# A change to a kernel

A Trainium2 kernel in raw Bass. Each change is traced through the code before it is run; then its result is given, and at the end why.

## The inputs

From the reference program:

~~~python
kernel_name = 'mk_flamingo_gated_d2_seqx_r4_b286a4'
~~~

The reference program's inputs, by name, type and shape:

~~~text
x: float32 [4, 1024, 256]
ctx_1024: float32 [4, 77, 256]
mask_BxS_ff1: float32 [4, 1024]
mask_BxS2_ik0: int32 [4, 77]
g_xattn: float32 [2]
g_ffn: float32 [2]
L0_xattn_Ws: float32 [256, 256]
L0_xattn_W: float32 [256, 256]
L0_xattn_w: float32 [256, 1]
L0_xattn_b: float32 [1, 256]
L0_xattn_Wcw: float32 [1, 256]
L0_xattn_bcw: float32 [1]
L0_xattn_Wcb: float32 [1, 256]
L0_xattn_bcb: float32 [1]
L0_ffn_W: float32 [256, 256]
L0_ffn_b: float32 [256]
L0_ffn_lora_down: float32 [4, 100]
L0_ffn_lora_up: float32 [50, 4]
L0_ffn_down_aux: float32 [100, 256]
L0_ffn_up_aux: float32 [256, 50]
L1_xattn_Wq: float32 [256, 256]
L1_xattn_bq: float32 [256]
L1_xattn_Wk: float32 [256, 256]
L1_xattn_bk: float32 [256]
L1_xattn_Wv: float32 [256, 256]
L1_xattn_bv: float32 [256]
L1_xattn_Wo: float32 [256, 256]
L1_xattn_bo: float32 [256]
L1_ffn_router_w: float32 [16, 256]
L1_ffn_bias: float32 [16]
L1_ffn_gate_w: float32 [16, 256, 256]
L1_ffn_up_w: float32 [16, 256, 256]
L1_ffn_down_w: float32 [16, 256, 256]
L1_ffn_sh_gate_w: float32 [256, 512]
L1_ffn_sh_up_w: float32 [256, 512]
L1_ffn_sh_down_w: float32 [512, 256]
~~~

## The kernel

This version passes the check below. Parts that the changes do not touch are left out, as marked.

~~~python
from contextlib import ExitStack
from dataclasses import dataclass
import numpy as np
import concourse.bass as bass
from concourse import mybir
F32 = mybir.dt.float32
F16 = mybir.dt.float16
I32 = mybir.dt.int32
ALU = mybir.AluOpType
ACT = mybir.ActivationFunctionType
AX = mybir.AxisListType.X
P = 128
D = 256
KC = D // P
B, S, TXT = 4, 1024, 77
TOK = 512
NT = TOK // P
STEPS = B * S // TOK
HALVES = S // TOK
HEADS, DH = 16, 16
HC = P // DH
PAIRS = HC * TXT
PH = PAIRS // 2
PCH = -(-PAIRS // P)
ROWS = [min(P, PAIRS - P * k) for k in range(PCH)]
GRP = -(-TXT // 4)
SL = 4 * GRP
E, NG, EPG, TOPG, TOPK = 16, 4, 4, 2, 4
EX = E + 2
NEG = -1e30
SCALE = 2.5
EPS = 1e-5
HRING = 3
SETS = 2 * GRP
SLOTS = 3 * EX
SOFT, FILM, KV, KVN, X1, LN2, LN2T, LIN, LN3, LN3T, QPROJ, PEAK, PEAKT, SCORES, PV, OT, WO, LN4, LN4T, ROUTE = (
    1, 4, 6, 5, 8, 9, 12, 14, 15, 18, 20, 22, 30, (31, 36), (35, 41), 42, 44, 45, 48, 50)
PEAK_SLOTS = [PEAK + u for u in range(NT * KC)]
SCORE_SLOTS = [first + k // 2 for first in SCORES for k in range(PCH)]
ROUTE_SLOTS = [ROUTE, ROUTE + 2, ROUTE + 3]
CHOOSE = 3
NORM1, NORM1T, FEAT, COPY = 0, 3, 5, 6
PRELUDE = [48, 49, 51, 53, 53]
PRELUDE0 = [42, 43, 45, 47, 53]
PHASES = [NORM1, NORM1 + 1, NORM1T, FEAT, COPY]
BUSY = (LN2T, LN3T, QPROJ, SCORES[0], SCORES[0] + 1, SCORES[0] + 2, SCORES[1], SCORES[1] + 1, OT, LN4T, PRELUDE[2])
# ... lines 47 to 50 left out
    def __init__(self, t):
        self.t, self.half = t, t % HALVES
    def at(self, per, k):
        return self.t * per + k
    def batch_at(self, per, k):
        return self.t // HALVES * per + k
    def batch(self):
        return self.t // HALVES
GROUPS = STEPS // 2
CHUNKS = 2 * NT
BLOCKS = 48
NPAIR = BLOCKS // 2
ROWS_G = BLOCKS * P
WORDS = NPAIR
PLACE = 4
XS = 47
SCATTER = 5
XGRING = 3
COMB = 5
LAST = STEPS + 2
FINAL = 12
SILU, PROD, HIGH, LOW, DOWN, ADD, KEEP, STORE = 1, 2, 4, 5, 8, 9, 11, 12
BEHIND = 2
ADD_LAG = 9
ROWS_RING = 8
# ... lines 76 to 94 left out
    def routed(s, u, g):
        p = nxt[g]
        nxt[g] += 1
        units.append(Unit(len(units), s * SLOTS + 3 * u, True, g=g, pair=p, r=g * NPAIR + p))
# ... lines 99 to 134 left out
UNITS = plan()
START = {v.at: v for v in UNITS}
OF_R = {v.r: v for v in UNITS if v.routed}
OF_S = {(v.tile, v.e, v.f): v for v in UNITS if not v.routed}
ENTRIES = [(v, b) for v in UNITS for b in range(len(v.entries))]
def began(T, lag):
    return START.get(T - lag)
def hid_free(v):
    return v.y_ps[1] if v.y_ps else UNITS[v.n + 1].y_ps[1]
def entry_free(n):
    v, b = ENTRIES[n]
    return v.y_ps[b] if v.routed else v.y_ps[1]
def group_stored(g):
    return [max(v.stored for v in UNITS if v.routed and v.g <= g and v.n % 4 == n) for n in range(4)]
def tanh_slots(st):
    return TANH_SLOTS1 if st.t == 1 else TANH_SLOTS
def on_dve(last, st):
    return st.t <= last
def preludes(i, sc):
    if sc is None or sc.t == STEPS - 1:
        return []
    slots = PRELUDE if sc.t else PRELUDE0
    return [(phase, Tile(sc.t + 1)) for phase, at in zip(PHASES, slots) if at == i]
class Chain:
    def __init__(self, eng, sem):
        self.eng, self.sem, self.n = eng, sem, 0
    def link(self, ins):
        ins.then_inc(self.sem, 1)
        self.n += 1
        self.eng.wait_ge(self.sem, self.n)
def build(nc, a, out):
    ctx = ExitStack()
    with ctx:
        ctx.enter_context(nc.allow_non_contiguous_dma(reason="small vectors and matrices, once"))
        def sb(name, shape, dt=F32):
            return ctx.enter_context(nc.sbuf_tensor(name, shape, dt))
        def sem(name):
            return ctx.enter_context(nc.semaphore(name))
        gate_hi, gate_lo, up_hi, up_lo = (sb(n, [P, EX, KC, D], F16) for n in
                                          ("gate_hi", "gate_lo", "up_hi", "up_lo"))
        down_dram = nc.dram_tensor("down_split", [EX, P, 2 * KC * D], F16, kind="Internal").ap()
        xs_dram = [nc.dram_tensor(f"xs_rows{n}", [ROWS_G, 2 * D], F16, kind="Internal").ap() for n in range(2)]
        y_dram = [nc.dram_tensor(f"y_rows{n}", [ROWS_G, D], F32, kind="Internal").ap() for n in range(GROUPS)]
        x_part = nc.dram_tensor("x_part", [STEPS, P, NT * D], F32, kind="Internal").ap()
        down = sb("down", [P, 4, 2, KC, D], F16)
        w_dram = nc.dram_tensor("w_split", [4, P, 2 * KC * D], F16, kind="Internal").ap()
# ... lines 181 to 216 left out
        peak = sb("peak", [P, NT, 32])
        peakT = sb("peakT", [P, TOK], F16)
        inv = sb("inv", [P, KC, NT, HC])
        smax, sden, snum = sb("smax", [P, NT]), sb("sden", [P, NT]), sb("snum", [P, 2, NT])
# ... lines 221 to 230 left out
        before = sb("before", [P, P], F16)
# ... lines 232 to 288 left out
        RING = len(stage)
        wq_tmp, wo_tmp = (t[:, :, :].rearrange("p k t -> p (k t)").rearrange("p (h k d) -> p h k d", h=2, k=KC) for t in (qT_hi, qT_lo))
        psF = ctx.enter_context(nc.psum_tensor("psF", [P, 3, 512], F32))
        psE = ctx.enter_context(nc.psum_tensor("psE", [P, 3, 512], F32))
        psY = ctx.enter_context(nc.psum_tensor("psY", [P, 2, 512], F32))
        RHO = 2
        consts = sem("consts")
        x_loaded = [sem("x_loaded0"), sem("x_loaded1")]
        xscan_loaded = sem("xscan_loaded")
# ... lines 298 to 305 left out
        slots_ready, ids_ready, scattered = sem("slots_ready"), sem("ids_ready"), sem("scattered")
        zero_filled = sem("zero_filled")
        xg_loaded = [sem(f"xg_loaded{n}") for n in range(XGRING)]
        y_stored = [sem(f"y_stored{n}") for n in range(4)]
# ... lines 310 to 351 left out
        def w256(w):
            return w.rearrange("(k p) n -> p k n", p=P)
        def expert(e, what):
            if e < E:
                return w256(a[f"L1_ffn_{what}_w"][e])
            s = e - E
            if what == "down":
                return w256(a["L1_ffn_sh_down_w"][s * D:(s + 1) * D, :])
            return w256(a[f"L1_ffn_sh_{what}_w"][:, s * D:(s + 1) * D])
        staged = [(e, what) for e in range(EX) for what in ("gate", "up", "down")]
        def run(prelude, slot):
            if prelude:
                for phase in PHASES:
                    prelude(phase, Tile(0))
            for s in range(LAST + 1):
                for i in range(SLOTS):
                    slot(i, s, Tile(s) if s < STEPS else None, Tile(s - 1) if 0 < s <= STEPS else None)
            for i in range(FINAL):
                slot(i, LAST + 1, None, None)
        def place_due(i, s):
            g = (s - 3) // 2
            return g if i == PLACE and s % 2 and 0 <= g < GROUPS else None
        def chunk_due(i, s, lag):
            g, c = (s - 6) // 2, (i - lag) // COMB
            due = s % 2 == 0 and 0 <= g < GROUPS - 1 and i >= lag and (i - lag) % COMB == 0 and c < CHUNKS
            return (g, c, g * CHUNKS + c) if due else None
        def gathers_before(n):
            return TOPK * (n // ROWS_RING - 1)
        def add_lag(s):
            return COMB - 2 if s == 6 else ADD_LAG
        def kv_stage(i, sc, st):
            if st is None:
                return (sc, i - KV0) if sc and sc.t == 0 else (None, 0)
            return (st, i - KV) if st.half == 0 and st.t else (None, 0)
        def kv_parts(n):
            if n < 4:
                c, cut = n // 2, slice(n % 2 * PH, (n % 2 + 1) * PH)
                return K_lo[:, c, cut], K_hi[:, c, cut], kv32[:, n % 2, 0:PH]
            m, rows = n - 4, ROWS[n - 4]
            return (V_lo[0:rows, m], V_hi[0:rows, m, :, 0:P],
                    kv32[0:rows, n % 2, 0:D].rearrange("p (c d) -> p c d", c=KC))
        block = ctx.enter_context(nc.Block())
        @block.sync
        def _(sp):
            def load_x(st):
                if st.t >= 2:
                    sp.wait_ge(part_stored[st.half], st.batch_at(16, 0))
                sp.dma_start(x[:, st.half], xv[st.t]).then_inc(x_loaded[st.half], 16)
            def load_scan(st):
                if st.t:
                    sp.wait_ge(xn_scan, st.at(1, 0))
                if st.t == STEPS - 1:
                    sp.wait_ge(added, CHUNKS)
                sp.dma_start(xscan[:, :, :], xv[st.t]).then_inc(xscan_loaded, 16)
# ... lines 406 to 413 left out
                sp.dma_start(dst, w256(a[name])).then_inc(small_loaded[n], 16)
            for n, name in enumerate(("Wcw", "Wcb")):
                sp.dma_start(wc_cols[:, n, :], a[f"L0_xattn_{name}"].rearrange("o (k p) -> p (o k)", p=P)).then_inc(wc_loaded, 16)
            for n, name in enumerate(("bcw", "bcb")):
                sp.dma_start(bc_row[:, n:n + 1], a[f"L0_xattn_{name}"].partition_broadcast(P)).then_inc(wc_loaded, 16)
            sp.dma_start(mask_int, a["mask_BxS2_ik0"].partition_broadcast(P)).then_inc(wc_loaded, 16)
            sp.dma_start(up_rows, a["L0_ffn_up_aux"].rearrange("(c p) u -> p c u", p=P)).then_inc(lora_loaded, 16)
            sp.dma_start(lora_dT[0:100], a["L0_ffn_lora_down"].rearrange("r d -> d r")).then_inc(lora_loaded, 16)
            sp.dma_start(lora_uT[0:4], a["L0_ffn_lora_up"].rearrange("u r -> r u")).then_inc(lora_loaded, 16)
            sp.dma_start(down_aux[0:100], a["L0_ffn_down_aux"]).then_inc(lora_loaded, 16)
            sp.dma_start(rw_rows[0:E], a["L1_ffn_router_w"].rearrange("e (k p) -> e k p", k=KC)).then_inc(lora_loaded, 16)
            for n, name in enumerate(("g_xattn", "g_ffn")):
                sp.dma_start(gains[:, 2 * n:2 * n + 2], a[name].partition_broadcast(P)).then_inc(rows_loaded, 16)
            for dst, name in ((bq, "L1_xattn_bq"), (bk, "L1_xattn_bk")):
                sp.dma_start(dst[:, :], a[name].rearrange("(k p) -> p k", p=P)).then_inc(rows_loaded, 16)
            for dst, name in ((b1_row, "L0_ffn_b"), (bo_row, "L1_xattn_bo"), (bv_row, "L1_xattn_bv"), (rbias, "L1_ffn_bias")):
                sp.dma_start(dst[:, :], a[name].partition_broadcast(P)).then_inc(rows_loaded, 16)
            load_scan(Tile(1))
            sp.wait_ge(setup_pe, 2)
            load_x(Tile(0))
            load_x(Tile(1))
            for n in range(len(staged) + RING):
                if n >= RING:
                    sp.wait_ge(split_done, n - RING + 1)
                    e, what = staged[n - RING]
                    if what == "down":
                        sp.dma_start(down_dram[e], hid[:, e % 4].rearrange("p a t -> p (a t)")).then_inc(down_stored[e % 4], 16)
                if n == RING + 14:
                    sp.wait_ge(setup_dve, 6)
                    for m, src in enumerate((w_lin[:, :, :, :], wo_tmp, wq_tmp, w_scan[:, :, :, :])):
                        sp.dma_start(w_dram[m], src.rearrange("p h k d -> p (h k d)")).then_inc(w_stored, 16)
                if n < len(staged):
                    e, what = staged[n]
                    sp.dma_start(stage[n % RING].rearrange("p (k d) -> p k d", k=KC), expert(e, what)).then_inc(stage_loaded[n % RING], 16)
            for n in range(4):
                sp.wait_ge(down_stored[n], 16 * len(range(n, EX, 4)))
            sp.wait_ge(consts, 11)
            zeros = peakT[2 * 32:P, :].unsqueeze(1)
            for rows in xs_dram:
                sp.dma_start(rows.rearrange("(n p) c -> p n c", p=P // 2),
                             zeros.to_broadcast([P // 2, ROWS_G // (P // 2), 2 * D])).then_inc(zero_filled, 16)
            def load_w(dst, m, loaded):
                sp.dma_start(dst[:, :, :, :].rearrange("p h k d -> p (h k d)"), w_dram[m]).then_inc(loaded, 16)
            def slot(i, s, sc, st):
                T = s * SLOTS + i
                if st and i == 2:
                    if st.t == 0:
                        sp.wait_ge(w_stored, 64)
                    sp.wait_ge(feat_ps, min(s + 1, STEPS))
                    load_w(w_scan, 2, w_scan_loaded)
                    if st.t:
                        sp.wait_ge(wo_ps, st.at(2, 0))
                        load_w(w_lin, 0, w_lin_loaded)
                if st and i == 18:
                    sp.wait_ge(lin_ps, st.at(2, 2))
                    load_w(w_lin, 1, w_lin_loaded)
                if st and i == 26 and s <= STEPS - 2:
                    sp.wait_ge(q_ps, st.at(2, 2))
                    load_w(w_scan, 3, w_scan_loaded)
                v = began(T, -6)
                if v and v.routed:
                    if v.pair == 0:
                        sp.wait_ge(scattered, 16 * CHUNKS * TOPK * (v.g + 1))
                    if v.r >= XGRING:
                        sp.wait_ge(up_ps, OF_R[v.r - XGRING].n + 1)
                    sp.dma_start_transpose(xg[:, v.r % XGRING], xs_dram[v.g % 2][v.pair * 2 * P:(v.pair + 1) * 2 * P, :]).then_inc(
                        xg_loaded[v.r % XGRING], 16)
                v = began(T, 3)
                if v and v.entries:
                    if v.routed:
                        if v.pair == 0:
                            sp.wait_ge(ids_ready, v.g + 1)
                        word = sp.value_load(ids[0:1, v.g % 2, v.pair:v.pair + 1])
                    for b, n in enumerate(v.entries):
                        if n >= 4:
                            sp.wait_ge(y_ps, entry_free(n - 4))
                        dst = down[:, n % 4].rearrange("p a b c -> p (a b c)")
# ... lines 491 to 497 left out
                if v and v.routed:
                    sp.wait_ge(y_used, v.y_used[0])
                    rows = y_dram[v.g][v.pair * 2 * P:(v.pair + 1) * 2 * P, :].rearrange("(b p) d -> p b d", p=P)
                    sp.dma_start(rows, y_out[v.n % 4].rearrange("p (b d) -> p b d", b=2)).then_inc(y_stored[v.n % 4], 16)
                if sc and 1 <= sc.t < STEPS - 1 and i == (44 if sc.t == STEPS - 2 else 3):
                    load_scan(Tile(s + 1))
# ... lines 504 to 529 left out
        def _(pool):
# ... lines 531 to 533 left out
            pool.affine_select(out=ident[:, :], in_=ident[:, :], compare_op=ALU.not_equal, fill=1.0,
                               base=0, pattern=[[-1, P]], channel_multiplier=1).then_inc(consts, 1)
            cn.link(pool.memset(wslide[:, :, :], 0.0))
            pool.wait_ge(text_loaded, 64)
            for k in range(KC):
                last = pool.tensor_tensor(wslide[:, k, 31:32], wslide[:, k, 31:32], wcol[:, k:k + 1], ALU.add)
            last.then_inc(consts, 1)
            cn.link(pool.memset(head_mask[:, :, :], 1.0))
            cn.link(pool.affine_select(out=head_mask[:, :, :], in_=head_mask[:, :, :], compare_op=ALU.is_ge, fill=0.0,
                                       base=0, pattern=[[-DH, HC], [0, TXT]], channel_multiplier=1))
            pool.affine_select(out=head_mask[:, :, :], in_=head_mask[:, :, :], compare_op=ALU.is_ge, fill=0.0,
                               base=DH - 1, pattern=[[DH, HC], [0, TXT]], channel_multiplier=-1).then_inc(consts, 1)
            cn.link(pool.memset(pair_mask[:, :, :, :], 1.0))
            cn.link(pool.affine_select(out=pair_mask[:, :, :, :], in_=pair_mask[:, :, :, :], compare_op=ALU.is_ge, fill=0.0,
                                       base=0, pattern=[[P, PCH], [-TXT, HC], [0, DH]], channel_multiplier=1))
            pool.affine_select(out=pair_mask[:, :, :, :], in_=pair_mask[:, :, :, :], compare_op=ALU.is_ge, fill=0.0,
                               base=TXT - 1, pattern=[[-P, PCH], [TXT, HC], [0, DH]], channel_multiplier=-1).then_inc(consts, 1)
            cn.link(pool.memset(head_sel[:, :, :, :], 0.0))
            pool.affine_select(out=head_sel[:, :, :, :], in_=head_sel[:, :, :, :], compare_op=ALU.not_equal, fill=1.0,
                               base=0, pattern=[[-HC, KC], [-1, HC], [0, TXT]], channel_multiplier=1).then_inc(consts, 1)
            cn.link(pool.memset(lower[:, :, :], 1.0))
            pool.affine_select(out=lower[:, :, :], in_=lower[:, :, :], compare_op=ALU.is_ge, fill=0.0,
                               base=-1, pattern=[[1, E], [-1, E]], channel_multiplier=0).then_inc(consts, 1)
            last = pool.tensor_copy(V_hi[:, :, :, P:P + HC], pair_mask[:, :, :, 0].unsqueeze(2).to_broadcast([P, PCH, KC, HC]))
            last.then_inc(consts, 1)
            pool.memset(peak[:, :, :], 0.0).then_inc(consts, 1)
            pool.memset(peakT[:, :], 0.0).then_inc(consts, 1)
            cn.link(pool.memset(ones[:, :], 1.0))
            pool.affine_select(out=before[:, :], in_=ones[:, :], compare_op=ALU.is_ge, fill=0.0,
                               base=-1, pattern=[[1, P]], channel_multiplier=-1).then_inc(consts, 1)
            pool.iota(iota[:, :], [[1, BLOCKS]], base=0, channel_multiplier=0,
                      allow_small_or_imprecise_dtypes=True).then_inc(consts, 1)
            def gather(n):
                g, c = n // CHUNKS, n % CHUNKS
                if n >= 2 * ROWS_RING:
                    pool.wait_ge(added, n - ROWS_RING + 1)
                dst = rows_ring[n % ROWS_RING] if g else xscan
                for k in range(TOPK):
                    pool.indirect_dma_start(dst[:, k], None, y_dram[g],
                                            bass.IndirectOffsetOnAxis(ap=slot_i[:, g % 2, c, k:k + 1], axis=0)).then_inc(
                        rows_got[n % ROWS_RING] if g else gathered, 16)
            def slot(i, s, sc, st):
                T = s * SLOTS + i
                if 2 <= s < STEPS + 2 and i == 0:
                    ex = Tile(s - 2)
                    low = lower[:, :, :].unsqueeze(1).to_broadcast([P, NT, E, E])
                    pool.wait_ge(compared, ex.at(1, 1))
                    rk.link(pool.tensor_tensor(rank_b, rank_b, low, ALU.mult))
                    pool.tensor_tensor(rank_a, rank_a, rank_b, ALU.add).then_inc(ranked, 1)
                v = began(T, LOW)
                if v:
                    n = v.n % 4
                    pool.wait_ge(ghi_done, v.n + 1)
                    pool.tensor_tensor(hid_lo[:, n], tile[:, v.n % 2], hid_hi[:, n], ALU.subtract).then_inc(glo_done, 1)
                if st and i == XS:
                    mine = xs[:, st.half]
                    pool.wait_ge(xn_ready, st.at(3, 3))
                    if st.t >= 2:
                        pool.wait_ge(scattered, 16 * CHUNKS * TOPK * (st.t // 2))
                    pool.tensor_copy(mine[:, :, 0:D], xn[:, :, :]).then_inc(xs_hi, 1)
                    pool.wait_ge(xs_hi, st.at(1, 1))
                    pool.tensor_tensor(mine[:, :, D:2 * D], xn[:, :, :], mine[:, :, 0:D], ALU.subtract).then_inc(xs_done, 1)
                g = (s - 3) // 2
                if s % 2 and 0 <= g < GROUPS and SCATTER <= i < SCATTER + 16:
                    if i == SCATTER:
                        pool.wait_ge(xs_done, 2 * g + 2)
                        pool.wait_ge(slots_ready, g + 1)
                        if g < 2:
                            pool.wait_ge(zero_filled, 32)
                        else:
                            for v in [OF_R[(g - 1) * NPAIR - 1 - m] for m in range(XGRING)]:
                                pool.wait_ge(xg_loaded[v.r % XGRING], 16 * (v.r // XGRING + 1))
                    for n in range(2 * (i - SCATTER), 2 * (i - SCATTER) + 2):
                        c, k = n // TOPK, n % TOPK
                        pool.indirect_dma_start(xs_dram[g % 2], bass.IndirectOffsetOnAxis(ap=slot_i[:, g % 2, c, k:k + 1], axis=0),
                                                xs[:, c // NT, c % NT], None).then_inc(scattered, 16)
                due = chunk_due(i, s, 0)
                if due:
                    g, c, n = due
                    if c == 0:
                        for m, count in enumerate(group_stored(g)):
                            pool.wait_ge(y_stored[m], count)
                        if s < STEPS:
                            pool.wait_ge(xn_scan, s + 1)
                        else:
                            pool.wait_ge(rho_part, STEPS * SETS)
                    if g == 0 and n:
                        pool.wait_ge(added, n)
                    gather(n)
                kst, k0 = kv_stage(i, sc, st)
                if kst and 0 <= k0 < KVN:
                    for n in range(2 * k0, min(2 * (k0 + 1), 9)):
                        pool.wait_ge(kv_hi, kst.batch_at(9, n + 1))
                        lo, hi, src = kv_parts(n)
                        pool.tensor_tensor(lo, src, hi, ALU.subtract).then_inc(kv_lo, 1)
                if st is None:
                    return
                for m in range(2 * PCH):
                    if i == SCORE_SLOTS[m] + 1:
                        k, rows = m % PCH, ROWS[m % PCH]
                        pool.wait_ge(p_hi_ready, st.at(2 * PCH, m + 1))
                        pool.tensor_tensor(p_lo[0:rows, k], p32[0:rows, m % 2], p_hi[0:rows, k], ALU.subtract).then_inc(p_lo_ready, 1)
            run(None, slot)
            for m, count in enumerate(group_stored(GROUPS - 1)):
                pool.wait_ge(y_stored[m], count)
            for c in range(CHUNKS):
                gather((GROUPS - 1) * CHUNKS + c)
        @block.tensor
        def _(pe):
            def product(out_, terms):
                for n, (lh, ll, rh, rl) in enumerate(terms):
                    pe.matmul(out_, lh, rh, start=n == 0, stop=False)
                    pe.matmul(out_, lh, rl, start=False, stop=False)
                    last = pe.matmul(out_, ll, rh, start=False, stop=n == len(terms) - 1)
                return last
            def turn(out_, in_, rows=P):
                return pe.transpose(out_, in_, ident[0:rows, 0:rows])
            pe.wait_ge(consts, 1)
            pe.wait_ge(text_loaded, 64)
            for b in range(B):
# ... lines 654 to 656 left out
            def setup(part):
# ... lines 658 to 664 left out
                if part == 1:
                    pe.wait_ge(wc_loaded, 80)
                    for n in range(2):
                        for k in range(KC):
                            last = pe.matmul(psE[:, n, 0:B * TXT], wc_cols[:, n, k:k + 1].to_broadcast([P, P]), ctxT[:, k, :],
                                             start=k == 0, stop=k == KC - 1)
                    last.then_inc(setup_pe, 1)
# ... lines 672 to 693 left out
            def routed_product(out_, w_hi, w_lo, e, f, v, b):
                mine = slice(b * P, (b + 1) * P)
                n = v.r % XGRING
                return product(out_, [(w_hi[:, bass.ds(e, 1), k, f * P:(f + 1) * P].rearrange("p o d -> p (o d)"),
                                       w_lo[:, bass.ds(e, 1), k, f * P:(f + 1) * P].rearrange("p o d -> p (o d)"),
                                       xg[:, n, k, mine], xg[:, n, KC + k, mine]) for k in range(KC)])
            def gate_up(v, bank, w_hi, w_lo):
                if v.routed:
                    for b in range(2):
                        for f in range(2):
                            cols = slice((2 * b + f) * P, (2 * b + f + 1) * P)
                            last = routed_product(psE[:, bank, cols], w_hi, w_lo, owners[v.n][b], f, v, b)
                    return last
                return product(psE[:, bank], [(w_hi[:, v.e, k, v.f * P:(v.f + 1) * P], w_lo[:, v.e, k, v.f * P:(v.f + 1) * P],
                                               eT_hi[:, k], eT_lo[:, k]) for k in range(KC)])
            def addresses(v):
                if v.pair == 0:
                    pe.wait_ge(ids_ready, v.g + 1)
                word = pe.value_load(ids[0:1, v.g % 2, v.pair:v.pair + 1])
                owners[v.n] = [pe.snap((word >> (4 * b)) & 15, min_val=0, max_val=E - 1) for b in range(2)]
                for e in owners[v.n]:
                    for c in range(2 * KC):
                        pe.lower_val((e * (KC * D) + c * P) * 2)
            def gate(v):
                if v.n == 0:
                    pe.wait_ge(split_done, len(staged))
                if v.n >= 2:
                    pe.wait_ge(g_done, v.n - 1)
                if v.routed:
                    pe.wait_ge(xg_loaded[v.r % XGRING], 16 * (v.r // XGRING + 1))
                else:
                    pe.wait_ge(lo_ready, Tile(v.tile).at(8, 8))
                gate_up(v, 2 * v.n % 3, gate_hi, gate_lo).then_inc(gate_ps, 1)
            def up(v):
                if v.n >= 1:
                    pe.wait_ge(silu_done, v.n)
                gate_up(v, (2 * v.n + 1) % 3, up_hi, up_lo).then_inc(up_ps, 1)
                owners.pop(v.n, None)
# ... lines 732 to 751 left out
            def positions():
                chosen = sel[:, :, :].rearrange("p c e -> p (c e)")
                width = CHUNKS * E
                pe.matmul(psF[:, 1, 0:width], before[:, :], chosen, start=True, stop=False)
                for c in range(1, CHUNKS):
                    pe.matmul(psF[:, 1, c * E:width], ones[:, :], chosen[:, 0:width - c * E], start=False, stop=c == CHUNKS - 1)
                for c in range(CHUNKS):
                    last = pe.matmul(psF[:, 1, width:width + E], ones[:, :], sel[:, c], start=c == 0, stop=c == CHUNKS - 1)
                return last
            def transpose_x(done):
                for c in range(KC):
                    for t in range(NT):
                        last = turn(psF[:, c, t * P:(t + 1) * P], xn[:, t, c * P:(c + 1) * P])
                    last.then_inc(done, 1)
            def rho_set(st, g, c):
                js = range(min(4, TXT - 4 * g))
                pe.wait_ge(h_ready, st.at(2 * TXT, 8 * g + (c + 1) * len(js)))
                for j in js:
                    last = pe.matmul(psF[32 * j:32 * j + 32, RHO, :], wslide[:, c, 31 - g:63 - g],
                                     tanh_tiles[:, st.at(SETS, 2 * g + c) % HRING, j],
                                     start=g == 0 and c == 0, stop=c == 1 and 4 * (g + 1) + j >= TXT)
                last.then_inc(rho_part, 1)
# ... lines 774 to 795 left out
            def scan(i, st):
                for s in range(SETS):
                    if i == tanh_slots(st)[s] + BEHIND:
                        if s == 0:
                            if st.t == 0:
                                pe.wait_ge(consts, 2)
                            else:
                                pe.wait_ge(rhoT_ready, st.at(1, 0))
                        rho_set(st, s // 2, s % 2)
            def slot(i, s, sc, st):
                T = s * SLOTS + i
# ... lines 807 to 830 left out
                if kst and 0 <= k0 < KVN:
# ... lines 832 to 840 left out
                    for n in range(2 * k0, min(2 * (k0 + 1), 9)):
# ... lines 842 to 848 left out
                        else:
                            m = n - 4
                            rows = ROWS[m]
                            last = product(psF[0:rows, n % 2, 0:D], [(flat_hi[:, k, m * P:m * P + rows],
                                                                      flat_lo[:, k, m * P:m * P + rows],
                                                                      Wvh[:, k, :], Wvl[:, k, :]) for k in range(KC)])
                        last.then_inc(kv_ps, 1)
# ... lines 856 to 910 left out
                for m in range(2 * PCH):
                    if i == SCORE_SLOTS[m]:
                        c, k, rows = m // PCH, m % PCH, ROWS[m % PCH]
                        if m == 0:
                            pe.wait_ge(peakT_ready, st.at(1, 1))
                        elif k == 0:
                            pe.wait_ge(o_ready, st.at(2, 1))
                        elif k >= 2:
                            pe.wait_ge(p_ready, st.at(2 * PCH, m - 1))
                        dst = psF[0:rows, k % 2]
                        cut = slice(k * P, k * P + rows)
                        pe.matmul(dst, K_hi[:, c, cut], qT_hi[:, c], start=True, stop=False)
                        pe.matmul(dst, K_hi[:, c, cut], qT_lo[:, c], start=False, stop=False)
                        pe.matmul(dst, K_lo[:, c, cut], qT_hi[:, c], start=False, stop=False)
                        pe.matmul(dst, head_sel[:, c].rearrange("p h t -> p (h t)")[:, cut], peakT[:, :],
                                  start=False, stop=True).then_inc(sc_ps, 1)
                if i in PV:
                    c = PV.index(i)
                    pe.wait_ge(p_lo_ready, st.at(2 * PCH, PCH * (c + 1)))
                    for t in range(NT):
                        cut, col = slice(t * P, (t + 1) * P), t % 2 * (P + HC)
                        for k in range(PCH):
                            rows = ROWS[k]
                            pe.matmul(psF[:, t // 2, col:col + P + HC], p_hi[0:rows, k, cut], V_hi[0:rows, k, c],
                                      start=k == 0, stop=False)
                            pe.matmul(psF[:, t // 2, col:col + P], p_hi[0:rows, k, cut], V_lo[0:rows, k, c],
                                      start=False, stop=False)
                            last = pe.matmul(psF[:, t // 2, col:col + P + HC], p_lo[0:rows, k, cut], V_hi[0:rows, k, c],
                                             start=False, stop=k == PCH - 1)
                    last.then_inc(pv_ps, 1)
# ... lines 941 to 957 left out
                    for t in range(NT):
                        last = product(psF[:, 0, t * E:(t + 1) * E],
                                       [(eT_hi[:, k, t * P:(t + 1) * P], eT_lo[:, k, t * P:(t + 1) * P],
                                         RWh[:, k, :], RWl[:, k, :]) for k in range(KC)])
                    last.then_inc(logit_ps, 1)
            run(prelude, slot)
        @block.scalar
        def _(act):
            def high_half(dst, ready, per, n, st, done, last=0):
                if on_dve(last, st):
                    return
                for c in range(KC):
                    act.wait_ge(ready, st.at(per, 2 * n + c + 1))
                    act.copy(dst[:, c], psF[:, c]).then_inc(done, 1)
            def prelude(j, st):
                if j == NORM1T:
                    high_half(xT_hi, xT_scan, 2, 0, st, hi_scan, last=2)
            def scan(i, st):
                for s in range(SETS):
                    if i == tanh_slots(st)[s]:
                        g, c = s // 2, s % 2
                        if s == 0:
                            act.wait_ge(feat_ready, st.at(1, 1))
                            if st.t == 0:
                                act.wait_ge(rows_loaded, 128)
                                act.activation(gains[:, :], gains[:, :], ACT.Tanh).then_inc(setup_act, 1)
                        js = range(min(4, TXT - 4 * g))
                        n = st.at(SETS, s)
                        if n >= HRING:
                            act.wait_ge(rho_part, n - HRING + 1)
                        for j in js:
                            col = st.batch() * TXT + 4 * g + j
                            act.activation(tanh_tiles[:, n % HRING, j], feat[:, c], ACT.Tanh,
                                           bias=text_bias[:, c, col:col + 1]).then_inc(h_ready, 1)
            def slot(i, s, sc, st):
                T = s * SLOTS + i
                if sc:
                    scan(i, sc)
                v = began(T, HIGH)
                if v:
                    n = v.n % 4
                    act.wait_ge(g_done, v.n + 1)
                    if v.n >= 4:
                        old = UNITS[v.n - 4]
                        if old.routed:
                            act.wait_ge(y_stored[n], old.stored)
                        else:
                            act.wait_ge(y_ps, hid_free(old))
                    else:
                        act.wait_ge(down_stored[n], 16 * len(range(n, EX, 4)))
                    act.copy(hid_hi[:, n], tile[:, v.n % 2]).then_inc(ghi_done, 1)
                v = began(T, SILU)
                if v:
                    act.wait_ge(gate_ps, v.n + 1)
                    if v.n >= 2:
                        act.wait_ge(glo_done, v.n - 1)
                    else:
                        act.wait_ge(split_done, len(staged))
                    act.activation(tile[:, v.n % 2], psE[:, 2 * v.n % 3], ACT.Silu).then_inc(silu_done, 1)
                for phase, nx in preludes(i, sc):
                    prelude(phase, nx)
                if st is None:
                    return
                if i == SOFT + 1:
                    act.wait_ge(sm_sub, st.at(1, 1))
                    act.activation(sm[:, 2], sm[:, 1], ACT.Exp).then_inc(sm_exp, 1)
                if i == FILM:
                    act.wait_ge(film_in, st.at(1, 1))
                    for n in range(2):
                        last = act.activation(film[:, n], film[:, n], ACT.Tanh, bias=bc_row[:, n:n + 1])
                    last.then_inc(film_ready, 1)
                if i == LN2T:
                    high_half(xT_hi, xT_ps, 8, 0, st, hi_ready)
# ... lines 1031 to 1036 left out
                if i == PEAKT:
                    act.wait_ge(peakT_ps, st.at(1, 1))
                    act.mul(peakT[0:32, :], psF[0:32, 0], -1.0).then_inc(peakT_ready, 1)
                for m in range(2 * PCH):
                    if i == SCORE_SLOTS[m]:
                        k, rows = m % PCH, ROWS[m % PCH]
                        act.wait_ge(sc_ps, st.at(2 * PCH, m + 1))
                        if m >= 2:
                            act.wait_ge(p_lo_ready, st.at(2 * PCH, m - 1))
                        act.activation(p32[0:rows, m % 2], psF[0:rows, k % 2], ACT.Exp).then_inc(p_ready, 1)
                if i == OT:
                    high_half(xT_hi, xT_ps, 8, 2, st, hi_ready)
# ... lines 1049 to 1058 left out
        def _(dve):
# ... lines 1060 to 1066 left out
            def split(ch, hi, lo, src):
                ch.link(dve.tensor_copy(hi, src))
                return dve.tensor_tensor(lo, src, hi, ALU.subtract)
# ... lines 1070 to 1072 left out
            def by_slot(dst, src, op):
                whole = TXT // 4
                d = dst.rearrange("p (j i) -> p i j", j=4)
                op(d[:, 0:whole, :], src[:, 0:4 * whole].rearrange("p (i j) -> p i j", j=4))
                su.link(op(d[:, whole, 0:TXT - 4 * whole], src[:, 4 * whole:TXT]))
            def setup(part):
# ... lines 1079 to 1112 left out
                if part == 5:
# ... lines 1114 to 1120 left out
                    su.link(dve.tensor_scalar(sh_scale[:, :], gains[:, 3:4], 1.0, None, ALU.mult))
                    dve.wait_ge(consts, 11)
            def split_expert(n):
                e, what = staged[n]
                dve.wait_ge(stage_loaded[n % RING], 16 * (n // RING + 1))
                if what == "down":
                    if e >= 4:
                        dve.wait_ge(down_stored[e % 4], 16 * (e // 4))
                    hi, lo, src = hid_hi[:, e % 4], hid_lo[:, e % 4], stage[n % RING]
                else:
                    hi, lo = (gate_hi, gate_lo) if what == "gate" else (up_hi, up_lo)
                    hi, lo, src = hi[:, e], lo[:, e], stage[n % RING].rearrange("p (k d) -> p k d", k=KC)
                split(su, hi, lo, src).then_inc(split_done, 1)
# ... lines 1134 to 1146 left out
            def inverse_root(ch, rstd):
                ch.link(dve.tensor_scalar(rstd.bitcast(I32), veps[:, :].bitcast(I32), -0.5, 1597463007.0,
                                          ALU.mult, ALU.add))
                for _ in range(3):
                    ch.link(dve.tensor_tensor(nwt[:, :], rstd, rstd, ALU.mult))
                    ch.link(dve.scalar_tensor_tensor(out=nwt[:, :], in0=nwt[:, :], scalar=-0.5, in1=veps[:, :],
                                                     op0=ALU.mult, op1=ALU.mult))
                    ch.link(dve.scalar_tensor_tensor(out=rstd, in0=nwt[:, :], scalar=1.5, in1=rstd,
                                                     op0=ALU.add, op1=ALU.mult))
            def normalise(ch, src, norm, done):
                inverse_root(ch, norm[:, 1])
                for t in range(NT):
                    last = dve.tensor_scalar(xn[:, t, :], src[:, t, :], norm[:, 0, t:t + 1], norm[:, 1, t:t + 1],
                                             ALU.subtract, ALU.mult)
                last.then_inc(done, 1)
            def low_half(hi, lo, ready, per, n, st, done, turned=xT_ps, last=0):
                for c in range(KC):
                    if on_dve(last, st):
                        dve.wait_ge(turned, st.at(per, 2 * n + c + 1))
                        dve.tensor_copy(hi[:, c], psF[:, c]).then_inc(ready, 1)
                    dve.wait_ge(ready, st.at(per, 2 * n + c + 1))
                    dve.tensor_tensor(lo[:, c], psF[:, c], hi[:, c], ALU.subtract).then_inc(done, 1)
            def compare(v, n, a_, b_):
                mine = v.unsqueeze(3).to_broadcast([P, NT, n, n])
                theirs = v.unsqueeze(2).to_broadcast([P, NT, n, n])
                dve.tensor_tensor(a_, theirs, mine, ALU.is_gt)
                return dve.tensor_tensor(b_, theirs, mine, ALU.is_equal)
            def break_ties(ch, n, b_):
                low = lower[:, 0:n, 0:n].unsqueeze(1).to_broadcast([P, NT, n, n])
                ch.link(dve.tensor_tensor(b_, b_, low, ALU.mult))
            def count(ch, dst, a_, b_):
                ch.link(dve.tensor_tensor(a_, a_, b_, ALU.add))
                ch.link(dve.tensor_reduce(dst, a_, AX, ALU.add))
            def route(part, st):
                score, biased = rs[:, 1], rs[:, 2]
                by = biased.rearrange("p t (g n) -> p t g n", g=NG)
                if part == 0:
                    dve.wait_ge(score_ready, st.at(1, 1))
                    fr.link(dve.tensor_scalar(score, rs[:, 0], 0.5, 0.5, ALU.mult, ALU.add))
                    fr.link(dve.tensor_tensor(biased, score, rbias[:, :].unsqueeze(1).to_broadcast([P, NT, E]), ALU.add))
                    group_scores(by)
                if part == 1:
                    mask_groups(by)
                if part == 2:
                    compare(rs[:, 6], E, rank_a, rank_b).then_inc(compared, 1)
            def group_scores(by):
                q4 = [rs[:, 3, :, 4 * n:4 * n + 4] for n in range(4)]
                dve.tensor_tensor(q4[0], by[:, :, :, 0], by[:, :, :, 1], ALU.max)
                dve.tensor_tensor(q4[1], by[:, :, :, 0], by[:, :, :, 1], ALU.min)
                dve.tensor_tensor(q4[2], by[:, :, :, 2], by[:, :, :, 3], ALU.max)
                fr.link(dve.tensor_tensor(q4[3], by[:, :, :, 2], by[:, :, :, 3], ALU.min))
                top, mid, rest_, second = [rs[:, 4, :, 4 * n:4 * n + 4] for n in range(4)]
                dve.tensor_tensor(top, q4[0], q4[2], ALU.max)
                dve.tensor_tensor(mid, q4[0], q4[2], ALU.min)
                fr.link(dve.tensor_tensor(rest_, q4[1], q4[3], ALU.max))
                fr.link(dve.tensor_tensor(second, mid, rest_, ALU.max))
                fr.link(dve.tensor_tensor(rs[:, 5, :, 0:4], top, second, ALU.add))
            def mask_groups(by):
                gscore, grank, chosen, off = [rs[:, 5, :, 4 * n:4 * n + 4] for n in range(4)]
                a4, b4 = (work[:, n:n + NT * NG * NG].rearrange("p (t e f) -> p t e f", t=NT, e=NG) for n in (0, 1024))
                fr.link(compare(gscore, NG, a4, b4))
                break_ties(fr, NG, b4)
                count(fr, grank, a4, b4)
                fr.link(dve.tensor_scalar(chosen, grank, float(TOPG), None, ALU.is_lt))
                fr.link(dve.tensor_scalar(off, chosen, 1.0, None, ALU.subtract))
                masked = rs[:, 6].rearrange("p t (g n) -> p t g n", g=NG)
                fr.link(dve.tensor_tensor(masked, by, chosen.unsqueeze(3).to_broadcast([P, NT, NG, EPG]), ALU.mult))
                fr.link(dve.tensor_tensor(masked, masked, off.unsqueeze(3).to_broadcast([P, NT, NG, EPG]), ALU.add))
            def choose(st):
                score = rs[:, 1]
# ... lines 1217 to 1225 left out
                rc.link(dve.tensor_scalar(scale, scale, SCALE, gains[:, 3:4], ALU.mult, ALU.mult))
                rc.link(dve.tensor_tensor(gw[:, mine], rs[:, 9], scale.unsqueeze(2).to_broadcast([P, NT, E]), ALU.mult))
            def place(g):
                n = g % 2
# ... lines 1230 to 1232 left out
                pl.link(dve.tensor_scalar(share, psF[:, 1, cols:cols + E], 1.0 / P, None, ALU.mult))
                pl.link(dve.tensor_tensor(over, share.unsqueeze(2).to_broadcast([P, E, 8]),
                                          iota[:, 0:8].unsqueeze(1).to_broadcast([P, E, 8]), ALU.is_gt))
                pl.link(dve.tensor_reduce(nblk, over, AX, ALU.add))
                pl.link(dve.tensor_tensor(lows, lower[:, :, :], nblk.unsqueeze(1).to_broadcast([P, E, E]), ALU.mult))
                pl.link(dve.tensor_reduce(first, lows, AX, ALU.add))
                pl.link(dve.tensor_tensor(past, first, nblk, ALU.add))
                dve.scalar_tensor_tensor(out=dest, in0=first.unsqueeze(1).to_broadcast([P, CHUNKS, E]), scalar=float(P),
                                         in1=psF[:, 1, 0:cols].rearrange("p (c e) -> p c e", c=CHUNKS),
                                         op0=ALU.mult, op1=ALU.add).then_inc(pos_read, 1)
                pl.link(dve.tensor_tensor(fill, iota[0:1, :].unsqueeze(2).to_broadcast([1, BLOCKS, E]),
                                          past[0:1].unsqueeze(1).to_broadcast([1, BLOCKS, E]), ALU.is_ge))
                pl.link(dve.tensor_reduce(owner, fill, AX, ALU.add))
# ... lines 1246 to 1265 left out
            def add_shared(v, b):
                dve.wait_ge(y_ps, v.y_ps[b])
                if v.e > E:
                    dve.wait_ge(y_used, OF_S[v.tile, E, 1].y_used[b])
                xt = x[:, v.tile % 2, 2 * b:2 * b + 2].rearrange("p t d -> p (t d)")
                dve.scalar_tensor_tensor(out=xt, in0=psY[:, (v.bank + b) % 2], scalar=sh_scale[:, 0:1], in1=xt,
                                         op0=ALU.mult, op1=ALU.add).then_inc(y_used, 1)
            def keep_rows(v):
                dve.wait_ge(y_ps, v.y_ps[1])
                dve.tensor_copy(y_out[v.n % 4], psY[:, v.bank % 2]).then_inc(y_used, 1)
            def add_rows(dst, rows, g, c):
                for k in range(TOPK):
                    last = dve.scalar_tensor_tensor(out=dst, in0=rows[:, k], scalar=wk[:, g % 2, c, k:k + 1], in1=dst,
                                                    op0=ALU.mult, op1=ALU.add)
                    if k < TOPK - 1:
                        ad.link(last)
                return last
# ... lines 1283 to 1301 left out
            def scan(i, st):
                if st.t == 0:
                    if i in (0, 3, 6, 10):
                        setup((0, 3, 6, 10).index(i) + 2)
                    for n in range(len(staged) * i // (SLOTS - 3), min(len(staged) * (i + 1) // (SLOTS - 3), len(staged))):
                        split_expert(n)
            def slot(i, s, sc, st):
                T = s * SLOTS + i
# ... lines 1310 to 1451 left out
                for m in range(2 * PCH):
                    if i == SCORE_SLOTS[m] + 1:
                        k, rows = m % PCH, ROWS[m % PCH]
                        dve.wait_ge(p_ready, st.at(2 * PCH, m + 1))
                        dve.tensor_copy(p_hi[0:rows, k], p32[0:rows, m % 2]).then_inc(p_hi_ready, 1)
                if i in PV:
                    c = PV.index(i)
# ... lines 1459 to 1477 left out
INPUTS = ["x", "ctx_1024", "mask_BxS2_ik0", "g_xattn", "g_ffn",
# ... lines 1479 to 1484 left out
def kernel(**inputs):
# ... lines 1486 to 1489 left out
    for name in INPUTS:
        v = np.ascontiguousarray(inputs[name])
        arrays[f"in_{name}"] = v
        args[name] = nc.dram_tensor(f"in_{name}", v.shape, mybir.dt.from_np(v.dtype), kind="ExternalInput").ap()
    out = nc.dram_tensor("out_x", (B, S, D), F32, kind="ExternalOutput").ap()
# ... lines 1495 to 1498 left out
~~~

## The check

Each version is built for the chip and then run in the instruction-level simulator with its race detector on. The run must end, and the outputs must be finite and agree with the reference within bounds. A version can fail by a data race, a semaphore race, a deadlock, NaN or inf, wrong values, a read of memory that it has not written, or a refusal by the build. The simulator fills memory that was never written with NaN and refuses most reads of bytes that still belong to an earlier tile. The race detector takes semaphore waits and drains, with what follows from them, as order. Queue order serves between TensorE's matmuls and transposes, except in the row-tile case below; on another engine it does not order a compute instruction's write after an earlier compute instruction's read, whatever the distance. It also counts as data races, when nothing orders them, two engines on one PSUM bank and 32-partition quadrant, reads included; two matmuls from different row tiles of one tiling mode into one bank and quadrant; and two Pool instructions in which different Q7 cores both read or both write the same 16 partitions, the cores being counted from each operand's start partition. A wait on an engine's compute instruction covers its earlier compute instructions. Most reads of SBUF or PSUM bytes last written under another tensor's name are refused, padding included.

## Change 1, to the kernel above

~~~diff
--- before.py
+++ after.py
@@ -447,11 +447,6 @@
                     sp.dma_start(stage[n % RING].rearrange("p (k d) -> p k d", k=KC), expert(e, what)).then_inc(stage_loaded[n % RING], 16)
             for n in range(4):
                 sp.wait_ge(down_stored[n], 16 * len(range(n, EX, 4)))
-            sp.wait_ge(consts, 11)
-            zeros = peakT[2 * 32:P, :].unsqueeze(1)
-            for rows in xs_dram:
-                sp.dma_start(rows.rearrange("(n p) c -> p n c", p=P // 2),
-                             zeros.to_broadcast([P // 2, ROWS_G // (P // 2), 2 * D])).then_inc(zero_filled, 16)
             def load_w(dst, m, loaded):
                 sp.dma_start(dst[:, :, :, :].rearrange("p h k d -> p (h k d)"), w_dram[m]).then_inc(loaded, 16)
             def slot(i, s, sc, st):
@@ -991,6 +986,11 @@
                                            bias=text_bias[:, c, col:col + 1]).then_inc(h_ready, 1)
             def slot(i, s, sc, st):
                 T = s * SLOTS + i
+                if s == 1 and i in (0, 24):
+                    act.wait_ge(consts, 11)
+                    zeros = peakT[2 * 32:P, :].unsqueeze(1)
+                    act.dma_start(xs_dram[i // 24].rearrange("(n p) c -> p n c", p=P // 2),
+                                  zeros.to_broadcast([P // 2, ROWS_G // (P // 2), 2 * D])).then_inc(zero_filled, 16)
                 if sc:
                     scan(i, sc)
                 v = began(T, HIGH)
~~~

### Trace

1. Hunk one removes from the sync engine's setup the wait `sp.wait_ge(consts, 11)`, the view `zeros`, and two DMAs from `peakT[64:128]` into `xs_dram[0]` and `xs_dram[1]`, each adding 16 to `zero_filled`. Hunk two adds to the scalar engine's `slot`, for `s == 1 and i in (0, 24)`, the same wait, the same view and one DMA per visit into `xs_dram[i // 24]`. No tensor, PSUM bank or size changes.

2. Is each buffer still filled exactly once? `run` calls `slot(i, s, ...)` for `s` from 0 to `LAST`, with `i` from 0 to SLOTS - 1 = 3*18 - 1 = 53. The guard holds at (s=1, i=0), where 0 // 24 = 0, and at (s=1, i=24), where 24 // 24 = 1. The added block stands before `if st is None: return`, so no early return skips it. A middle trip such as s=3 skips it, and the final trips carry s = LAST + 1. Two DMAs of 16 give `zero_filled` = 32.

3. Do the shapes fit? `peakT` is [128, 512] F16, and rows 64 to 127 unsqueezed are [64, 1, 512]. ROWS_G = 48*128 = 6144, so the broadcast is [64, 96, 512]. The destination with p=64 is also [64, 96, 512]. The dtypes match, so no cast needs the Pool queue, and only the source repeats elements. The Trainium skill's DMA page counts a plain DMA issued from ACT as HWDGE. With k = 16, each engine takes 4 partitions of 96 runs, about 384 descriptors against the 65,535 limit.

4. Who writes the source bytes, and is that write complete? `pool.memset(peakT[:, :], 0.0).then_inc(consts, 1)` writes them. The increments on `consts` are ident, wslide, head_mask, pair_mask, head_sel, lower, V_hi, peak, peakT, before and iota, which make 11. The wait for 11 therefore needs every one of them, the memset included. ACT performs that wait itself, directly before issuing the DMA.

5. Does a later write hit the source while the DMA is in flight? The visible one is `act.mul(peakT[0:32, :], psF[0:32, 0], -1.0)` at PEAKT = 30, first at s=1, after both issues on ACT. Issue order does not finish the DMA's reads, so program order closes nothing here. The partitions do: 0 to 31 are written and 64 to 127 are read. The score matmul only reads `peakT[:, :]`.

6. Can a scatter meet an unfinished fill? The first scatter is at s=3, g=0, i=5, after `if g < 2: pool.wait_ge(zero_filled, 32)`. At s=5, g=1 the same wait stands. Since 32 is the total of both DMAs, partial counts from two fills in flight cannot satisfy it early. The skill's warning about two DMAs sharing a semaphore concerns intermediate thresholds, and none is printed here.

7. Can the transposes read `xs_dram` before its fill, now that the fill has left the sync queue? For pair 0 of each group, SP waits `scattered` at 16*CHUNKS*TOPK*(v.g + 1); with CHUNKS = 8 that is 512 for g=0. Pool issues all 32 scatters of the group after its `zero_filled` wait, so fill, scatter and transpose are ordered by semaphores. Later pairs follow the same SP wait. For g=2 and above, Pool waits `xg_loaded` on earlier transposes before overwriting, and no fill remains.

8. Does removing SP's `consts` wait uncover anything? The SP work printed next waits on `w_stored`, `feat_ps`, `scattered`, `ids_ready` and its own ring semaphores. It reads `w_dram`, `xs_dram` and `ids`, none of which the `consts` memsets make. The `down_stored` waits remain.

9. Can the ACT wait form a cycle? Pool raises `consts` to 11 before its own `run`, needing only `text_loaded` among the printed waits. ACT issues both fills in its s=1 stream without waiting for their completion. Pool needs them at s=3. Before i=24 of s=1, ACT waits on setup and on work of tiles 0 and 1; no printed wait there needs the s=3 scatter. The body of `plan` is left out, but routed transposes start only after scattering.

10. Does the new queue conflict with transposes? The fills are ordinary DMAs, and the skill says a transpose next to ordinary DMAs needs nothing. Neighbouring ACT instructions touch tanh tiles, PSUM and hidden halves, none of them `xs_dram`.

11. No fault follows from the printed lines. The riskiest new access is the fill of `xs_dram[1]` issued at s=1, i=24, closed by `pool.wait_ge(zero_filled, 32)` before the first scatter. The forecast is a pass.

Verdict before the run: it passes the check (chance of passing: 93 in 100).

### Result

The version passed the check. It also gave the right result on a Trainium2 chip.

## Why change 1 passed

A near version produced NaN or inf:

~~~text
NonfiniteError: xs_rows0 has 70656 nan elements, 53.90625%
~~~

From that version to this one:

~~~diff
--- before.py
+++ after.py
@@ -448,6 +448,4 @@
             for n in range(4):
                 sp.wait_ge(down_stored[n], 16 * len(range(n, EX, 4)))
-            sp.wait_ge(consts, 11)
-            zeros = peakT[2 * 32:P, :].unsqueeze(1)
             def load_w(dst, m, loaded):
                 sp.dma_start(dst[:, :, :, :].rearrange("p h k d -> p (h k d)"), w_dram[m]).then_inc(loaded, 16)
@@ -596,5 +594,7 @@
                         pool.wait_ge(xs_done, 2 * g + 2)
                         pool.wait_ge(slots_ready, g + 1)
-                        if g >= 2:
+                        if g < 2:
+                            pool.wait_ge(zero_filled, 32)
+                        else:
                             for v in [OF_R[(g - 1) * NPAIR - 1 - m] for m in range(XGRING)]:
                                 pool.wait_ge(xg_loaded[v.r % XGRING], 16 * (v.r // XGRING + 1))
@@ -987,4 +987,9 @@
             def slot(i, s, sc, st):
                 T = s * SLOTS + i
+                if s == 1 and i in (0, 24):
+                    act.wait_ge(consts, 11)
+                    zeros = peakT[2 * 32:P, :].unsqueeze(1)
+                    act.dma_start(xs_dram[i // 24].rearrange("(n p) c -> p n c", p=P // 2),
+                                  zeros.to_broadcast([P // 2, ROWS_G // (P // 2), 2 * D])).then_inc(zero_filled, 16)
                 if sc:
                     scan(i, sc)
~~~

The risk is the padding in `xs_dram`. Each buffer has ROWS_G = 6144 rows. A group scatters 32 times, each from one [128, 512] slice of `xs`, so at most 4096 rows are written; SP then transposes blocks of 2*P = 256 rows. Rows that no scatter reached must already hold written, finite values: here, for g = 0 and 1, zeros. The added block keeps this right: `if s == 1 and i in (0, 24)` issues one fill for each buffer, from the `peakT` rows 64 to 127 that the Pool memset zeroed before `act.wait_ge(consts, 11)` passes. For g = 0 and 1, `pool.wait_ge(zero_filled, 32)` then holds the scatters until both fills have landed, so no late zero can overwrite a scattered row.

The near version has no fill and no `zero_filled` wait. Its message counts 70656 NaN elements at 53.90625%, so the access covered 131072 elements, which is 256 rows of 512; 70656 / 512 = 138 unwritten rows. That matches one pair's transposing read; the message does not name the instruction, so it is likely. The deciding rule comes from the check: memory never written holds NaN. The run shows the need for the fill. A fill without the wait is not run; the code says it would leave fill and scatter unordered.

The trace in hindsight. Step 2 with step 6 decided it: both buffers are filled once, and Pool waits for the full 32. The trace did not say that unscattered padding rows are what needs the fill; the near run shows it.

Step 9 says "needing only `text_loaded` among the printed waits". Pool also waits on its own count at each `cn.link`, eight in the printed setup; Pool's own earlier instructions meet them, so the no-cycle finding stands. Step 8's lists are incomplete: SP also waits on `wo_ps`, `lin_ps`, `q_ps`, `y_used`, `xn_scan` and `added`, and reads `y_out` and the input `x`.

The recounts of 11, 384, 32 and 512 hold. Step 9 rests on the unprinted `plan` and left-out lines; the pass settles its doubt about a hang for the simulated run, and the correct chip run shows none there.

To carry over. When the zero fill of a scattered, padded DRAM buffer moves to another engine's queue, check that every buffer is still filled once, that the issuing engine is ordered after the write of the zero source by waits or drains, and that the first scatter into a buffer waits for the full completion count of its fill, or of all fills where they share one semaphore.
